# A change to a kernel

A Trainium2 kernel in raw Bass. Each change is traced through the code before it is run; then its result is given, and at the end why.

## The inputs

From the reference program:

~~~python
kernel_name = 'mk_seq_preln_d1_jaxref_r8_5d7cf7'
~~~

The reference program's inputs, by name, type and shape:

~~~text
L0_attn_hidden_states: float32 [32, 256, 128]
L0_attn_Wq: float32 [128, 128]
L0_attn_Wk: float32 [128, 128]
L0_attn_Wv: float32 [128, 128]
L0_attn_Wg: float32 [128, 128]
L0_attn_Wo: float32 [128, 128]
L0_attn_lepe_w: float32 [128, 1, 5]
L0_attn_lepe_b: float32 [128]
L0_ffn_kernel: bfloat16 [128, 128]
L0_ffn_input_scale: float32 [1]
L0_ffn_kernel_scale: float32 [1]
L0_ffn_bias: bfloat16 [128]
~~~

## The kernel

This version passes the check below. Parts that the changes do not touch are left out, as marked.

~~~python
from contextlib import ExitStack
import concourse.bass as bass
from concourse import mybir
P = 128
D = 128
B, S = 32, 256
H, DK = 8, 16
HALF = DK // 2
TAPS = 5
EPS = 1e-5
ROPE_BASE = 10000.0
TPB = S // P
BPU = 2
TPU = TPB * BPU
U = B // BPU
W = TPU * P
NW = D + H
LAG = 4
NX = 4
F32 = mybir.dt.float32
BF16 = mybir.dt.bfloat16
F8 = mybir.dt.float8e4
I32 = mybir.dt.int32
ALU = mybir.AluOpType
ACT = mybir.ActivationFunctionType
def live(u):
    return 0 <= u < U
def reach(k):
    off = k - TAPS // 2
    return max(0, -off), min(S, S - off)
def count(u, back=0):
    return min(u - back, U - 1) + 1
def build(nc, x, wq, wk, wv, wg, wo, lepe_w, lepe_b, ffn_w, s_in, s_k, ffn_b,
          cos_c, sin_c, ident_c, mask_c, out):
    ctx = ExitStack()
    with ctx:
        def sb(name, shape, dt=F32):
            return ctx.enter_context(nc.sbuf_tensor(name, shape, dt))
        def sem(name):
            return ctx.enter_context(nc.semaphore(name))
        cos_t = sb("cos_t", [P, TPB, 2 * D])
        sin_t = sb("sin_t", [P, TPB, 2 * D])
        ident = sb("ident", [P, P])
        identb = sb("identb", [P, P], BF16)
        mask = sb("mask", [P, NW])
        w_raw = sb("w_raw", [P, 5, D])
# ... lines 47 to 53 left out
        fwq = sb("fwq", [P, D], BF16)
        fb = sb("fb", [P, D], BF16)
        sc = sb("sc", [P, 2])
        rsc = sb("rsc", [P, 2])
        ysc = sb("ysc", [P, 1])
        small = sb("small", [P, 2], I32)
        qv = sb("qv", [P, W])
        qe = sb("qe", [P, W])
# ... lines 62 to 81 left out
        acc = sb("acc", [P, 2, BPU, S])
        outer = sb("outer", [P, 2, BPU, S])
        den = sb("den", [P, TPU, H])
        rden = sb("rden", [P, TPU, H])
        t1 = sb("t1", [P, 2, TPU, D])
        t2 = sb("t2", [P, W])
        oT = sb("oT", [P, 2, W])
        x2 = sb("x2", [P, 3, TPU, D])
        st2 = sb("st2", [P, 2, BPU, 6])
        ve2 = sb("ve2", [P, 2, TPU])
        nm2 = sb("nm2", [P, 2, TPU])
        rs2 = sb("rs2", [P, 2, TPU])
        nmr2 = sb("nmr2", [P, 2, TPU])
        h2 = sb("h2", [P, 2, TPU, D], BF16)
        q8 = sb("q8", [P, 2, W], F8)
        q16 = sb("q16", [P, W], BF16)
        yb = sb("yb", [P, 2, TPU, D], BF16)
        yc = sb("yc", [P, 2, TPU, D], BF16)
        ob = sb("ob", [P, 2, TPU, D])
        p_num = ctx.enter_context(nc.psum_tensor("p_num", [P, TPU, 2 * D], F32))
        bank = [ctx.enter_context(nc.psum_tensor(f"bank{n}", [P, W], F32)) for n in range(2, 8)]
        p_qk = [b[:].rearrange("p (a h d) -> p a h d", a=TPB, h=2) for b in (bank[2], bank[0])]
        p_v = bank[5][:].rearrange("p (t d) -> p t d", t=TPU)
        p_kv = bank[2][:, 0:BPU * NW].rearrange("p (j e) -> p j e", j=BPU)
        p_h2T = bank[5][:, 0:W // 2].bitcast(BF16)
        p_hT = bank[5]
        p_proj = bank[4][:].rearrange("p (t d) -> p t d", t=TPU)
        p_gT = bank[4]
        p_vT = bank[3][:].rearrange("p (j s) -> p j s", j=BPU)
        p_t1T = bank[1]
        p_qT = bank[1]
        p_y = bank[5]
        x_in = [sem(f"x_in{n}") for n in range(NX)]
        w_in = sem("w_in")
        rope_in = sem("rope_in")
        c_in = sem("c_in")
        ob_free = [sem(f"ob_free{n}") for n in range(2)]
        setup_pe = sem("setup_pe")
        w_ready = sem("w_ready")
        proj_ready = sem("proj_ready")
        rounding = [sem(f"rounding{n}") for n in range(N_ROUNDING)]
        w_chain = sem("w_chain")
        const_set = sem("const_set")
        bf16_ready = sem("bf16_ready")
        stats1_done = sem("stats1_done")
        ve1_done = sem("ve1_done")
        pow1_done = sem("pow1_done")
        nmr1_done = sem("nmr1_done")
        h_done = sem("h_done")
        hT_filled = sem("hT_filled")
        hT_done = sem("hT_done")
        qk_filled = [sem(f"qk_filled{j}") for j in range(BPU)]
        v_filled = sem("v_filled")
        v_done = sem("v_done")
        rope_done = [sem(f"rope_done{j}") for j in range(BPU)]
        qk_done = [sem(f"qk_done{j}") for j in range(BPU)]
        vT_filled = sem("vT_filled")
        tap2_done = sem("tap2_done")
# ... lines 140 to 148 left out
        rden_done = sem("rden_done")
        t1_done = sem("t1_done")
        t1T_filled = sem("t1T_filled")
        t2_done = sem("t2_done")
        gT_filled = sem("gT_filled")
        oT_done = sem("oT_done")
        proj_filled = sem("proj_filled")
        x2_done = sem("x2_done")
        stats2_done = sem("stats2_done")
        ve2_done = sem("ve2_done")
        pow2_done = sem("pow2_done")
        nmr2_done = sem("nmr2_done")
        h2_done = sem("h2_done")
        h2T_filled = sem("h2T_filled")
        q8_done = sem("q8_done")
        y_filled = sem("y_filled")
        yb_done = sem("yb_done")
        yc_done = sem("yc_done")
        ob_done = sem("ob_done")
        x_v = x.rearrange("(u j) (a p) d -> u p (j a) d", j=BPU, p=P)
        out_v = out.rearrange("(u j) (a p) d -> u p (j a) d", j=BPU, p=P)
        block = ctx.enter_context(nc.Block())
        @block.sync
        def _(sp):
            def load_x(u):
                if not live(u):
                    return
                if u >= NX:
                    sp.wait_ge(x2_done, count(u, NX))
                sp.dma_start(xs[:, u % NX], x_v[u]).then_inc(x_in[u % NX], 16)
            def store(u):
                if not live(u):
                    return
                sp.wait_ge(ob_done, count(u))
                sp.dma_start(out_v[u], ob[:, u % 2]).then_inc(ob_free[u % 2], 16)
            load_x(0)
            sp.dma_start(ident[:], ident_c).then_inc(w_in, 16)
            sp.dma_start(w_raw[:, 4], wo).then_inc(w_in, 16)
            for dst, src in ((cos_t[:], cos_c), (sin_t[:], sin_c)):
                sp.dma_start(dst, src).then_inc(rope_in, 16)
            load_x(1)
            for dst, src in ((conv_w[:], lepe_w.rearrange("c a k -> c (a k)")),
                             (conv_b[:], lepe_b.rearrange("(c a) -> c a", a=1)),
                             (mask[:], mask_c),
                             (fw[:], ffn_w),
                             (fb[:], ffn_b.rearrange("(a c) -> a c", a=1).broadcast_to([P, D])),
                             (sc[:, 0:1], s_in.rearrange("(a c) -> a c", a=1).broadcast_to([P, 1])),
                             (sc[:, 1:2], s_k.rearrange("(a c) -> a c", a=1).broadcast_to([P, 1]))):
                sp.dma_start(dst, src).then_inc(c_in, 16)
            for t in range(1, U + LAG):
                load_x(t + 1)
                store(t - 4)
            for n in range(2):
                sp.wait_ge(ob_free[n], 16 + 16 * (U // 2))
        @block.scalar
        def _(act):
            for n, w in enumerate((wq, wk, wv, wg)):
                act.dma_start(w_raw[:, n], w).then_inc(w_in, 16)
            act.wait_ge(const_set, 1)
            nc.scalar.activation(scratch[:], minus_half[:, 0:1], ACT.Identity)
            def var_eps1(u):
                s = u % 2
                act.wait_ge(stats1_done, count(u))
                if u >= 2:
                    act.wait_ge(nmr1_done, count(u, 2))
                stats = st1[:, s].rearrange("p b (a k) -> p (b a) k", k=3)
                nc.scalar.activation(nm1[:, s], stats[:, :, 1], ACT.Copy, scale=-1.0)
                nc.scalar.activation(ve1[:, s], stats[:, :, 2], ACT.Identity, scale=1.0 / D,
                                     bias=eps[:, 0:1]).then_inc(ve1_done, 1)
            def norm1(u):
                s = u % 2
                act.wait_ge(nmr1_done, count(u))
                if u >= 2:
                    act.wait_ge(hT_filled, count(u, 2))
                for t in range(TPU):
                    last = nc.scalar.activation(h[:, s, t], xs[:, u % NX, t], ACT.Identity, scale=rs1[:, s, t:t + 1],
                                                bias=nmr1[:, s, t:t + 1])
                last.then_inc(h_done, 1)
            def move_hT(u):
                s = u % 3
                act.wait_ge(hT_filled, count(u))
                if u >= 3:
                    act.wait_ge(gT_filled, count(u, 3))
                    act.wait_ge(num_filled, count(u, 3))
                for j in range(BPU):
                    last = nc.scalar.activation(hT[:, s, j * S:(j + 1) * S], p_hT[:, j * S:(j + 1) * S], ACT.Copy,
                                                accum_out=hsum[:, s, j:j + 1])
                last.then_inc(hT_done, 1)
            def move_v(u):
                act.wait_ge(v_filled, count(u))
                if u >= 3:
                    act.wait_ge(kv_filled, count(u, 3))
                nc.scalar.activation(v[:, u % 3, :, 0:D], p_v, ACT.Copy).then_inc(v_done, 1)
            def conv_outer(u):
                lo, hi = reach(ACT_TAP)
                off = ACT_TAP - TAPS // 2
                act.wait_ge(vT_filled, count(u))
                if u == 0:
                    act.wait_ge(c_in, 16 * N_LOADS)
                if u >= 2:
                    act.wait_ge(acc_done, count(u, 2))
                nc.scalar.activation(outer[:, u % 2, :, lo:hi], p_vT[:, :, lo + off:hi + off], ACT.Copy,
                                     scale=conv_w[:, ACT_TAP:ACT_TAP + 1]).then_inc(outer_done, 1)
            def conv_middle(u):
                act.wait_ge(vT_filled, count(u))
                if u == 0:
                    act.wait_ge(c_in, 16 * N_LOADS)
                if u >= 2:
                    act.wait_ge(t2_done, count(u, 2))
                nc.scalar.activation(acc[:, u % 2], p_vT, ACT.Identity, scale=conv_w[:, TAPS // 2:TAPS // 2 + 1],
                                     bias=conv_b[:, 0:1]).then_inc(tap2_done, 1)
            def move_qT(u):
                act.wait_ge(qT_filled, count(u))
                if u >= 2:
                    act.wait_ge(num_filled, count(u, 2))
                nc.scalar.activation(qT[:, u % 2], p_qT[:], ACT.Copy).then_inc(qT_done, 1)
            def var_eps2(u):
                s = u % 2
                act.wait_ge(stats2_done, count(u))
                if u >= 2:
                    act.wait_ge(nmr2_done, count(u, 2))
                stats = st2[:, s].rearrange("p b (a k) -> p (b a) k", k=3)
                nc.scalar.activation(nm2[:, s], stats[:, :, 1], ACT.Copy, scale=-1.0)
                nc.scalar.activation(ve2[:, s], stats[:, :, 2], ACT.Identity, scale=1.0 / D,
                                     bias=eps[:, 0:1]).then_inc(ve2_done, 1)
            def norm2(u):
                s = u % 2
                act.wait_ge(nmr2_done, count(u))
                if u >= 2:
                    act.wait_ge(h2T_filled, count(u, 2))
                for t in range(TPU):
                    last = nc.scalar.activation(h2[:, s, t], x2[:, u % 3, t], ACT.Identity, scale=rs2[:, s, t:t + 1],
                                                bias=nmr2[:, s, t:t + 1])
                last.then_inc(h2_done, 1)
            def quantise_if_small(u, is_small):
                with act.If(is_small == 1):
                    act.wait_ge(h2T_filled, count(u))
                    act.nop(nofuse=True)
                    nc.scalar.activation(q8[:, u % 2], p_h2T, ACT.Copy, scale=rsc[:, 0:1],
                                         saturate=False).then_inc(q8_done, 1)
            def move_y(u):
                act.wait_ge(y_filled, count(u))
                if u >= 2:
                    act.wait_ge(yc_done, count(u, 2))
                nc.scalar.activation(yb[:, u % 2], p_y[:].rearrange("p (t d) -> p t d", t=TPU), ACT.Copy,
                                     scale=ysc[:, 0:1]).then_inc(yb_done, 1)
            var_eps1(0)
            norm1(0)
            move_hT(0)
            var_eps1(1)
            norm1(1)
            move_v(0)
            var_eps1(2)
# ... lines 302 to 354 left out
            var_eps1(15)
            norm2(11)
            move_v(14)
            move_qT(13)
            quantise_if_small(11, is_small)
            conv_middle(14)
            conv_outer(14)
            norm1(15)
            move_y(11)
            move_qT(14)
            move_hT(15)
            var_eps2(12)
            norm2(12)
            move_v(15)
            conv_outer(15)
            conv_middle(15)
            move_qT(15)
            quantise_if_small(12, is_small)
            var_eps2(13)
            move_y(12)
            norm2(13)
            quantise_if_small(13, is_small)
            var_eps2(14)
            move_y(13)
            norm2(14)
            var_eps2(15)
            quantise_if_small(14, is_small)
            move_y(14)
            norm2(15)
            quantise_if_small(15, is_small)
            move_y(15)
        @block.gpsimd
        def _(pool):
            nc.gpsimd.memset(minus_half[:], -0.5)
            nc.gpsimd.memset(eps[:], EPS)
            for n in range(2):
                nc.gpsimd.memset(ob[:, n, 0, 0:1], 0.0).then_inc(ob_free[n], 16)
            nc.gpsimd.memset(w_v[:, D:NW], 0.0)
            nc.gpsimd.memset(v[:, :, :, D:NW], 1.0).then_inc(const_set, 1)
            pool.wait_ge(const_set, 1)
            def pow1(u):
                s = u % 2
                pool.wait_ge(ve1_done, count(u))
                if u >= 2:
                    pool.wait_ge(h_done, count(u, 2))
                nc.gpsimd.tensor_tensor(rs1[:, s], ve1[:, s], minus_half[:], ALU.pow).then_inc(pow1_done, 1)
                pool.wait_ge(pow1_done, count(u))
                nc.gpsimd.tensor_tensor(nmr1[:, s], nm1[:, s], rs1[:, s], ALU.mult).then_inc(nmr1_done, 1)
            def pow2(u):
                s = u % 2
                pool.wait_ge(ve2_done, count(u))
                if u >= 2:
                    pool.wait_ge(h2_done, count(u, 2))
                nc.gpsimd.tensor_tensor(rs2[:, s], ve2[:, s], minus_half[:], ALU.pow).then_inc(pow2_done, 1)
                pool.wait_ge(pow2_done, count(u))
                nc.gpsimd.tensor_tensor(nmr2[:, s], nm2[:, s], rs2[:, s], ALU.mult).then_inc(nmr2_done, 1)
            def add_rope(u, j):
                pool.wait_ge(rope_done[j], count(u))
                if u >= 2:
                    pool.wait_ge(kv_filled, count(u, 2))
                    pool.wait_ge(qT_filled, count(u, 2))
                nc.gpsimd.tensor_tensor(
                    qk[:, u % 2, j].rearrange("p q t d -> p t q d"),
                    rc[:, j].rearrange("p a h (q d) -> p (a h) q d", q=2),
                    rs[:, j].rearrange("p a h (q d) -> p (a h) q d", q=2), ALU.add).then_inc(qk_done[j], 1)
            def sum_outer(u):
                s = u % 2
                lo, hi = reach(ACT_TAP)
                pool.wait_ge(outer_done, count(u))
                pool.wait_ge(tap_done[-1], count(u))
                part = acc[:, s, :, lo:hi]
                nc.gpsimd.tensor_tensor(part, part, outer[:, s, :, lo:hi], ALU.add).then_inc(acc_done, 1)
            def add_bias(u):
                s = u % 2
                pool.wait_ge(yb_done, count(u))
                nc.gpsimd.tensor_tensor(yc[:, s], yb[:, s], fb[:].unsqueeze(1).to_broadcast([P, TPU, D]),
                                        ALU.add).then_inc(yc_done, 1)
            def final_sum(u):
                s = u % 2
                pool.wait_ge(yc_done, count(u))
                pool.wait_ge(ob_free[s], 16 * (u // 2) + 16)
                nc.gpsimd.tensor_tensor(ob[:, s], x2[:, u % 3], yc[:, s], ALU.add).then_inc(ob_done, 1)
            pow1(0)
            pow1(1)
# ... lines 439 to 454 left out
            for t in range(6, 15):
# ... lines 456 to 459 left out
                add_bias(t - 5)
                final_sum(t - 5)
                pow2(t - 4)
            add_rope(12, 1)
            add_rope(12, 0)
            sum_outer(12)
            pow1(14)
            add_bias(10)
            final_sum(10)
            add_rope(13, 1)
            add_rope(13, 0)
# ... lines 471 to 473 left out
            add_rope(14, 1)
            add_rope(14, 0)
            add_bias(11)
            final_sum(11)
            pow2(12)
            sum_outer(14)
            add_rope(15, 1)
            add_rope(15, 0)
            pow2(13)
            sum_outer(15)
            add_bias(12)
            final_sum(12)
            pow2(14)
            add_bias(13)
            final_sum(13)
            pow2(15)
            add_bias(14)
            final_sum(14)
            add_bias(15)
            final_sum(15)
        @block.vector
        def _(dve):
            links = [0]
            def link(ins):
                links[0] += 1
                ins.then_inc(w_chain, 1)
                dve.wait_ge(w_chain, links[0])
            def set_up_projections():
                dve.wait_ge(setup_pe, 1)
                pw = p_num[:, 0:2, :].rearrange("p t d -> p (t d)").rearrange("p (w d) -> p w d", w=4)
                for n in range(2):
                    nc.vector.tensor_copy(w_qk[:, :, n].rearrange("p a (h f) -> p a h f", h=H),
                                          pw[:, n].rearrange("p (h a f) -> p a h f", h=H, a=2))
                nc.vector.tensor_copy(w_v[:, 0:D], pw[:, 2])
                nc.vector.tensor_copy(w_g[:], pw[:, 3])
                nc.vector.tensor_copy(w_o[:], p_num[:, 2, 0:D]).then_inc(proj_ready, 1)
            def set_up_ffn():
                dve.wait_ge(c_in, 16 * N_LOADS)
                nc.vector.tensor_copy(identb[:], ident[:]).then_inc(bf16_ready, 1)
                link(nc.vector.reciprocal(rsc[:], sc[:]))
                nc.vector.tensor_tensor(ysc[:], sc[:, 0:1], sc[:, 1:2], ALU.mult)
                link(nc.vector.tensor_tensor(qr[:, 0:1], rsc[:, 0:1], rsc[:, 0:1], ALU.mult))
                link(nc.vector.tensor_scalar(small[:, 0:1], qr[:, 0:1], SMALL ** 2, 1.0, ALU.is_le, ALU.mult))
                link(nc.vector.tensor_scalar(qv[:, 0:D], fw[:], rsc[:, 1:2], None, ALU.mult))
                round_e4m3fn(fwq[:], D, lambda n, ins: link(ins))
                nc.vector.tensor_copy(qe[:, 0:1], ysc[:]).then_inc(w_ready, 1)
            def round_e4m3fn(dst, cols, link_nth):
                val, e, r, n = (b[:, 0:cols] for b in (qv, qe, qr, qn))
                link_nth(0, nc.vector.tensor_scalar(e.bitcast(I32), val.bitcast(I32), 0x7F800000, None,
                                                    ALU.bitwise_and))
                link_nth(1, nc.vector.tensor_scalar(e, e, 2.0 ** -6, 1.5 * 2.0 ** 20, ALU.max, ALU.mult))
                link_nth(2, nc.vector.tensor_tensor(r, val, e, ALU.add))
                link_nth(3, nc.vector.tensor_tensor(r, r, e, ALU.subtract))
                link_nth(4, nc.vector.tensor_tensor(n, r, r, ALU.mult))
                link_nth(5, nc.vector.tensor_scalar(n, n, 448.0 ** 2, 3e38, ALU.is_gt, ALU.mult))
                link_nth(6, nc.vector.tensor_scalar(n, n, 3e38, 0.0, ALU.mult, ALU.mult))
                link_nth(7, nc.vector.tensor_tensor(dst, r, n, ALU.add))
            def quantise_if_wide(u, is_small):
                def link_nth(n, ins):
                    ins.then_inc(rounding[n], 1)
                    dve.wait_ge(rounding[n], count(u))
                    dve.nop(nofuse=True)
                with dve.If(is_small == 0):
                    dve.wait_ge(h2T_filled, count(u))
                    dve.nop(nofuse=True)
                    link_nth(8, nc.vector.tensor_scalar(qv[:], p_h2T, rsc[:, 0:1], None, ALU.mult))
                    round_e4m3fn(q16[:], W, link_nth)
                    nc.vector.tensor_copy(qe[:, 0:1], rsc[:, 0:1]).then_inc(q8_done, 1)
            def stats1(u):
                s = u % 2
                dve.wait_ge(x_in[u % NX], (u // NX) * 16 + 16)
                if u >= 2:
                    dve.wait_ge(ve1_done, count(u, 2))
                for b in range(BPU):
                    pair = xs[:, u % NX, TPB * b:TPB * (b + 1)].rearrange("p a d -> p d a")
                    last = nc.vector.bn_stats(st1[:, s, b], pair)
                last.then_inc(stats1_done, 1)
            def rope(u, j):
                dve.wait_ge(qk_filled[j], count(u))
                if u >= 1:
                    dve.wait_ge(qk_done[j], count(u, 1))
                nc.vector.tensor_tensor(rc[:, j], p_qk[j], cos_t[:].rearrange("p a (h d) -> p a h d", h=2),
                                        ALU.mult)
                nc.vector.tensor_tensor(rs[:, j], p_qk[j][:, :, ::-1, :],
                                        sin_t[:].rearrange("p a (h d) -> p a h d", h=2),
                                        ALU.mult).then_inc(rope_done[j], 1)
            def conv_tap(u, n):
                k = DVE_TAPS[n]
# ... lines 562 to 569 left out
                nc.vector.scalar_tensor_tensor(out=part, in0=p_vT[:, :, lo + off:hi + off],
                                               scalar=conv_w[:, k:k + 1], in1=part, op0=ALU.mult,
                                               op1=ALU.add).then_inc(tap_done[n], 1)
            def mask_kv(u):
                s = u % 2
                dve.wait_ge(kv_filled, count(u))
                if u == 0:
                    dve.wait_ge(c_in, 16 * N_LOADS)
                if u >= 2:
                    dve.wait_ge(num_filled, count(u, 2))
                nc.vector.tensor_tensor(kvs[:, s], p_kv, mask[:].unsqueeze(1).to_broadcast([P, BPU, NW]),
                                        ALU.mult).then_inc(kvs_done, 1)
            def invert(u):
                dve.wait_ge(num_filled, count(u))
                nc.vector.tensor_scalar(den[:], p_num[:, :, D:NW], float(S), None, ALU.add).then_inc(den_done, 1)
                dve.wait_ge(den_done, count(u))
                nc.vector.reciprocal(rden[:], den[:]).then_inc(rden_done, 1)
            def divide(u):
                dve.wait_ge(rden_done, count(u))
                if u >= 2:
                    dve.wait_ge(t1T_filled, count(u, 2))
                nc.vector.tensor_tensor(t1[:, u % 2].rearrange("p t (h e) -> p t h e", h=H),
                                        p_num[:, :, 0:D].rearrange("p t (h e) -> p t h e", h=H),
                                        rden[:].unsqueeze(3).to_broadcast([P, TPU, H, DK]),
                                        ALU.mult).then_inc(t1_done, 1)
            def add_lepe(u):
                dve.wait_ge(t1T_filled, count(u))
                dve.wait_ge(acc_done, count(u))
                nc.vector.tensor_tensor(t2[:], p_t1T[:], acc[:, u % 2].rearrange("p j s -> p (j s)"),
                                        ALU.add).then_inc(t2_done, 1)
            def gate(u):
                dve.wait_ge(t2_done, count(u))
                dve.wait_ge(gT_filled, count(u))
                if u >= 2:
                    dve.wait_ge(proj_filled, count(u, 2))
                nc.vector.tensor_tensor(oT[:, u % 2], p_gT[:], t2[:], ALU.mult).then_inc(oT_done, 1)
            def residual(u):
                dve.wait_ge(proj_filled, count(u))
                if u >= 3:
                    dve.wait_ge(ob_done, count(u, 3))
                nc.vector.tensor_tensor(x2[:, u % 3], p_proj, xs[:, u % NX], ALU.add).then_inc(x2_done, 1)
            def stats2(u):
                s = u % 2
                dve.wait_ge(x2_done, count(u))
                if u >= 2:
                    dve.wait_ge(ve2_done, count(u, 2))
                for b in range(BPU):
                    pair = x2[:, u % 3, TPB * b:TPB * (b + 1)].rearrange("p a d -> p d a")
                    last = nc.vector.bn_stats(st2[:, s, b], pair)
                last.then_inc(stats2_done, 1)
# ... lines 620 to 716 left out
            divide(14)
            quantise_if_wide(12, is_small)
            residual(13)
            conv_tap(15, 0)
            stats2(13)
            add_lepe(14)
            conv_tap(15, 1)
            mask_kv(15)
            conv_tap(15, 2)
            gate(14)
            invert(15)
            divide(15)
            quantise_if_wide(13, is_small)
            residual(14)
            stats2(14)
            add_lepe(15)
            gate(15)
            quantise_if_wide(14, is_small)
            residual(15)
            stats2(15)
            quantise_if_wide(15, is_small)
        @block.tensor
        def _(pe):
            pe.wait_ge(w_in, 16 * 6)
            for n in range(4):
                nc.tensor.transpose(p_num[:, n // 2, (n % 2) * D:(n % 2 + 1) * D], w_raw[:, n], ident[:])
            nc.tensor.transpose(p_num[:, 2, 0:D], w_raw[:, 4], ident[:]).then_inc(setup_pe, 1)
            def qk_tile(u, q_or_k, t):
                a = t % TPB
                return qk[:, u % 2, t // TPB, q_or_k, 2 * a:2 * a + 2].rearrange("p h d -> p (h d)")
            def wait_freed(freed):
                for semaphore, unit in freed:
                    pe.wait_ge(semaphore, unit + 1)
            def transpose_h(u, *freed):
                pe.wait_ge(h_done, count(u))
                wait_freed(freed)
                for t in range(TPU):
                    last = nc.tensor.transpose(p_hT[:, t * P:(t + 1) * P], h[:, u % 2, t], ident[:])
                last.then_inc(hT_filled, 1)
            def project_qk(u, j, *freed):
                pe.wait_ge(hT_done, count(u))
                if u == 0:
                    pe.wait_ge(proj_ready, 1)
                wait_freed(freed)
                for a in range(TPB):
                    t = TPB * j + a
                    last = nc.tensor.matmul(p_qk[j][:, a].rearrange("p h d -> p (h d)"),
                                            hT[:, u % 3, t * P:(t + 1) * P],
                                            w_qk[:].rearrange("p a q d -> p (a q d)"), start=True, stop=True)
                last.then_inc(qk_filled[j], 1)
            def project_v(u, *freed):
                pe.wait_ge(hT_done, count(u))
                if u == 0:
                    pe.wait_ge(proj_ready, 1)
                wait_freed(freed)
                for t in range(TPU):
                    last = nc.tensor.matmul(p_v[:, t], hT[:, u % 3, t * P:(t + 1) * P], w_v[:, 0:D], start=True, stop=True)
                last.then_inc(v_filled, 1)
            def project_g(u, *freed):
                pe.wait_ge(hT_done, count(u))
                if u == 0:
                    pe.wait_ge(proj_ready, 1)
                wait_freed(freed)
                nc.tensor.matmul(p_gT[:], w_g[:], hT[:, u % 3], start=True, stop=True).then_inc(gT_filled, 1)
            def transpose_v(u, *freed):
                pe.wait_ge(v_done, count(u))
                wait_freed(freed)
                for t in range(TPU):
                    a = t % TPB
                    last = nc.tensor.transpose(p_vT[:, t // TPB, a * P:(a + 1) * P], v[:, u % 3, t, 0:D], ident[:])
                last.then_inc(vT_filled, 1)
            def transpose_q(u, *freed):
                pe.wait_ge(qk_done[0], count(u))
                pe.wait_ge(qk_done[1], count(u))
                wait_freed(freed)
                for t in range(TPU):
                    last = nc.tensor.transpose(p_qT[:, t * P:(t + 1) * P], qk_tile(u, 0, t), ident[:])
                last.then_inc(qT_filled, 1)
            def key_value(u, *freed):
                pe.wait_ge(qk_done[0], count(u))
                pe.wait_ge(qk_done[1], count(u))
                pe.wait_ge(v_done, count(u))
                if u == 0:
                    pe.wait_ge(const_set, 1)
                wait_freed(freed)
                for t in range(TPU):
                    last = nc.tensor.matmul(p_kv[:, t // TPB], qk_tile(u, 1, t), v[:, u % 3, t],
                                            start=(t % TPB == 0), stop=(t % TPB == TPB - 1))
                last.then_inc(kv_filled, 1)
            def sum_v(u, *freed):
                pe.wait_ge(hT_done, count(u))
                if u == 0:
                    pe.wait_ge(const_set, 1)
                    pe.wait_ge(proj_ready, 1)
                wait_freed(freed)
                for j in range(BPU):
                    nc.tensor.matmul(p_num[:, TPB * j:TPB * (j + 1), 0:NW],
                                     hsum[:, u % 3, j:j + 1].to_broadcast([P, P]),
                                     w_v[:].unsqueeze(1).to_broadcast([P, TPB, NW]), start=True, stop=False)
            def attend(u):
                pe.wait_ge(qT_done, count(u))
                pe.wait_ge(kvs_done, count(u))
                for t in range(TPU):
                    last = nc.tensor.matmul(p_num[:, t, 0:NW], qT[:, u % 2, t * P:(t + 1) * P],
                                            kvs[:, u % 2, t // TPB], start=False, stop=(t % TPB == TPB - 1))
                last.then_inc(num_filled, 1)
            def transpose_t1(u, *freed):
                pe.wait_ge(t1_done, count(u))
                wait_freed(freed)
                for t in range(TPU):
                    last = nc.tensor.transpose(p_t1T[:, t * P:(t + 1) * P], t1[:, u % 2, t], ident[:])
                last.then_inc(t1T_filled, 1)
            def project_o(u, *freed):
                pe.wait_ge(oT_done, count(u))
                wait_freed(freed)
                for t in range(TPU):
                    last = nc.tensor.matmul(p_proj[:, t], oT[:, u % 2, t * P:(t + 1) * P], w_o[:], start=True, stop=True)
                last.then_inc(proj_filled, 1)
            def transpose_h2(u, *freed):
                pe.wait_ge(h2_done, count(u))
                wait_freed(freed)
                if u == 0:
                    pe.wait_ge(bf16_ready, 1)
                for t in range(TPU):
                    last = nc.tensor.transpose(p_h2T[:, t * P:(t + 1) * P], h2[:, u % 2, t], identb[:])
                last.then_inc(h2T_filled, 1)
            def ffn(u, is_small, *freed):
                pe.wait_ge(q8_done, count(u))
                wait_freed(freed)
                pe.nop(nofuse=True)
                def products(q):
                    for t in range(TPU):
                        last = nc.tensor.matmul(p_y[:, t * P:(t + 1) * P], q[:, t * P:(t + 1) * P], fwq[:],
                                                start=True, stop=True)
                    last.then_inc(y_filled, 1)
                with pe.If(is_small == 1):
                    products(q8[:, u % 2])
                with pe.If(is_small == 0):
                    products(q16)
            transpose_h(0)
            project_qk(0, 1)
            project_qk(0, 0)
            project_v(0, (hT_done, 0))
            project_g(0)
            transpose_v(0)
            transpose_h(1, (v_done, 0))
            key_value(0, (rope_done[0], 0))
            transpose_q(0)
            sum_v(0)
            project_qk(1, 1, (rope_done[1], 0))
            project_v(1, (hT_done, 1))
            attend(0)
# ... lines 869 to 871 left out
            transpose_t1(0, (qT_done, 0))
            sum_v(1, (t1_done, 0))
            project_v(2, (hT_done, 2))
            project_qk(2, 1, (rope_done[1], 1))
# ... lines 876 to 936 left out
            sum_v(13, (t1_done, 12))
            ffn(11, is_small, (q8_done, 11))
            attend(13)
            project_o(12, (oT_done, 12))
            transpose_q(14, (qT_done, 13))
            key_value(14, (rope_done[0], 14))
            transpose_h(15, (yb_done, 11))
            project_g(13, (x2_done, 12))
            transpose_t1(13, (qT_done, 14))
            project_qk(15, 1, (rope_done[1], 14))
            project_qk(15, 0, (kvs_done, 14))
            sum_v(14, (t1_done, 13))
            project_v(15, (hT_done, 15))
            attend(14)
            transpose_v(15, (tap_done[-1], 14))
            project_o(13, (oT_done, 13))
            transpose_h2(12, (v_done, 15))
            transpose_q(15, (t2_done, 13))
            key_value(15, (rope_done[0], 15))
            transpose_t1(14, (qT_done, 15))
            sum_v(15, (t1_done, 14))
            ffn(12, is_small, (q8_done, 12))
            project_g(14, (x2_done, 13))
            attend(15)
            project_o(14, (oT_done, 14))
            transpose_h2(13, (yb_done, 12))
            transpose_t1(15, (t2_done, 14))
            ffn(13, is_small, (q8_done, 13))
            project_g(15, (x2_done, 14))
            project_o(15, (oT_done, 15))
            transpose_h2(14, (yb_done, 13))
            ffn(14, is_small, (q8_done, 14))
            transpose_h2(15, (yb_done, 14))
            ffn(15, is_small, (q8_done, 15))
N_LOADS = 7
DVE_TAPS = (1, 3, 0)
ACT_TAP = 4
N_ROUNDING = 9
SMALL = 21.0
_INS = ["L0_attn_hidden_states", "L0_attn_Wq", "L0_attn_Wk", "L0_attn_Wv", "L0_attn_Wg", "L0_attn_Wo",
        "L0_attn_lepe_w", "L0_attn_lepe_b", "L0_ffn_kernel", "L0_ffn_input_scale", "L0_ffn_kernel_scale",
        "L0_ffn_bias"]
def shape_constants():
    import numpy as np
    f32 = np.float32
    inv = (1.0 / np.float32(ROPE_BASE) ** (np.arange(0, DK, 2, dtype=f32) / np.float32(DK))).astype(f32)
    ang = np.arange(S, dtype=f32)[:, None] * inv[None, :]
    tab = ang.reshape(TPB, P, 1, HALF).transpose(1, 0, 2, 3)
    tab = np.broadcast_to(tab, (P, TPB, 2 * H, HALF)).reshape(P, TPB, D)
    cos, sin = np.cos(tab).astype(f32), np.sin(tab).astype(f32)
    cos_c = np.concatenate([cos, cos], axis=-1)
    sin_c = np.concatenate([-sin, sin], axis=-1)
    row_head = (np.arange(D) % (D // 2)) // HALF
    col_head = np.arange(D) // DK
    scale = f32(DK) ** f32(-0.5)
    mask = (row_head[:, None] == col_head[None, :]).astype(f32) * scale
    hmask = (row_head[:, None] == np.arange(H)[None, :]).astype(f32) * scale
    return {"cos": cos_c, "sin": sin_c, "ident": np.eye(P, dtype=f32),
            "mask": np.concatenate([mask, hmask], axis=1)}
def kernel(**inputs):
# ... lines 997 to 1003 left out
    for name, a in named:
        arrays[f"in_{name}_dram"] = a
        args.append(nc.dram_tensor(f"in_{name}_dram", a.shape, _mybir.dt.from_np(a.dtype), kind="ExternalInput").ap())
    args.append(nc.dram_tensor("out_dram", (B, S, D), F32, kind="ExternalOutput").ap())
# ... lines 1008 to 1011 left out
~~~

## The check

Each version is built for the chip and then run in the instruction-level simulator with its race detector on. The run must end, and the outputs must be finite and agree with the reference within bounds. A version can fail by a data race, a semaphore race, a deadlock, NaN or inf, wrong values, a read of memory that it has not written, or a refusal by the build. The simulator fills memory that was never written with NaN and refuses most reads of bytes that still belong to an earlier tile.

## Change 1, to the kernel above

~~~diff
--- before.py
+++ after.py
@@ -16,6 +16,7 @@
 W = TPU * P
 NW = D + H
 LAG = 4
+LAST = U - 1
 NX = 4
 F32 = mybir.dt.float32
 BF16 = mybir.dt.bfloat16
@@ -165,6 +166,13 @@
         yb_done = sem("yb_done")
         yc_done = sem("yc_done")
         ob_done = sem("ob_done")
+        end_h2_done = [sem(f"end_h2_done{j}") for j in range(BPU)]
+        end_h2T_filled = [sem(f"end_h2T_filled{j}") for j in range(BPU)]
+        end_q8_done = [sem(f"end_q8_done{j}") for j in range(BPU)]
+        end_y_filled = [sem(f"end_y_filled{j}") for j in range(BPU)]
+        end_yb_done = [sem(f"end_yb_done{j}") for j in range(BPU)]
+        end_yc_done = [sem(f"end_yc_done{j}") for j in range(BPU)]
+        end_ob_done = [sem(f"end_ob_done{j}") for j in range(BPU)]
         x_v = x.rearrange("(u j) (a p) d -> u p (j a) d", j=BPU, p=P)
         out_v = out.rearrange("(u j) (a p) d -> u p (j a) d", j=BPU, p=P)
         block = ctx.enter_context(nc.Block())
@@ -177,7 +185,7 @@
                     sp.wait_ge(x2_done, count(u, NX))
                 sp.dma_start(xs[:, u % NX], x_v[u]).then_inc(x_in[u % NX], 16)
             def store(u):
-                if not live(u):
+                if not 0 <= u < LAST:
                     return
                 sp.wait_ge(ob_done, count(u))
                 sp.dma_start(out_v[u], ob[:, u % 2]).then_inc(ob_free[u % 2], 16)
@@ -198,8 +206,12 @@
             for t in range(1, U + LAG):
                 load_x(t + 1)
                 store(t - 4)
-            for n in range(2):
-                sp.wait_ge(ob_free[n], 16 + 16 * (U // 2))
+            for j in range(BPU):
+                sp.wait_ge(end_ob_done[j], 1)
+                half = slice(TPB * j, TPB * (j + 1))
+                sp.dma_start(out_v[LAST][:, half], ob[:, LAST % 2, half]).then_inc(ob_free[LAST % 2], 16)
+            sp.wait_ge(ob_free[0], 16 + 16 * (U // 2))
+            sp.wait_ge(ob_free[LAST % 2], 16 + 16 * (U // 2) + 16)
         @block.scalar
         def _(act):
             for n, w in enumerate((wq, wk, wv, wg)):
@@ -280,6 +292,26 @@
                     last = nc.scalar.activation(h2[:, s, t], x2[:, u % 3, t], ACT.Identity, scale=rs2[:, s, t:t + 1],
                                                 bias=nmr2[:, s, t:t + 1])
                 last.then_inc(h2_done, 1)
+            def end_norm2():
+                s = LAST % 2
+                act.wait_ge(nmr2_done, count(LAST))
+                act.wait_ge(h2T_filled, count(LAST, 2))
+                for t in range(TPB):
+                    last = nc.scalar.activation(h2[:, s, t], x2[:, LAST % 3, t], ACT.Identity,
+                                                scale=rs2[:, s, t:t + 1], bias=nmr2[:, s, t:t + 1])
+                last.then_inc(end_h2_done[0], 1)
+            def end_quantise(j, is_small):
+                with act.If(is_small == 1):
+                    act.wait_ge(end_h2T_filled[j], 1)
+                    act.nop(nofuse=True)
+                    nc.scalar.activation(q8[:, LAST % 2, j * S:(j + 1) * S], p_h2T[:, j * S:(j + 1) * S], ACT.Copy,
+                                         scale=rsc[:, 0:1], saturate=False).then_inc(end_q8_done[j], 1)
+            def end_move_y():
+                half = slice(TPB, TPU)
+                act.wait_ge(end_y_filled[1], 1)
+                act.wait_ge(yc_done, count(LAST, 2))
+                nc.scalar.activation(yb[:, LAST % 2, half], p_num[:, half, 0:D], ACT.Copy,
+                                     scale=ysc[:, 0:1]).then_inc(end_yb_done[1], 1)
             def quantise_if_small(u, is_small):
                 with act.If(is_small == 1):
                     act.wait_ge(h2T_filled, count(u))
@@ -380,9 +412,10 @@
             var_eps2(15)
             quantise_if_small(14, is_small)
             move_y(14)
-            norm2(15)
-            quantise_if_small(15, is_small)
-            move_y(15)
+            end_norm2()
+            end_quantise(0, is_small)
+            end_quantise(1, is_small)
+            end_move_y()
         @block.gpsimd
         def _(pool):
             nc.gpsimd.memset(minus_half[:], -0.5)
@@ -489,8 +522,6 @@
             pow2(15)
             add_bias(14)
             final_sum(14)
-            add_bias(15)
-            final_sum(15)
         @block.vector
         def _(dve):
             links = [0]
@@ -528,6 +559,42 @@
                 link_nth(5, nc.vector.tensor_scalar(n, n, 448.0 ** 2, 3e38, ALU.is_gt, ALU.mult))
                 link_nth(6, nc.vector.tensor_scalar(n, n, 3e38, 0.0, ALU.mult, ALU.mult))
                 link_nth(7, nc.vector.tensor_tensor(dst, r, n, ALU.add))
+            def end_norm2():
+                s = LAST % 2
+                dve.wait_ge(nmr2_done, count(LAST))
+                dve.wait_ge(h2T_filled, count(LAST, 2))
+                for t in range(TPB, TPU):
+                    last = nc.vector.tensor_scalar(h2[:, s, t], x2[:, LAST % 3, t], rs2[:, s, t:t + 1],
+                                                   nmr2[:, s, t:t + 1], ALU.mult, ALU.add)
+                last.then_inc(end_h2_done[1], 1)
+            def end_quantise_if_wide(is_small):
+                def link_nth(n, ins):
+                    ins.then_inc(rounding[n], 1)
+                    dve.wait_ge(rounding[n], count(LAST))
+                    dve.nop(nofuse=True)
+                with dve.If(is_small == 0):
+                    dve.wait_ge(end_h2T_filled[0], 1)
+                    dve.wait_ge(end_h2T_filled[1], 1)
+                    dve.nop(nofuse=True)
+                    link_nth(8, nc.vector.tensor_scalar(qv[:], p_h2T, rsc[:, 0:1], None, ALU.mult))
+                    round_e4m3fn(q16[:], W, link_nth)
+                    for j in range(BPU):
+                        nc.vector.tensor_copy(qe[:, j:j + 1], rsc[:, 0:1]).then_inc(end_q8_done[j], 1)
+            def end_half(j):
+                s, half = LAST % 2, slice(TPB * j, TPB * (j + 1))
+                if j == 0:
+                    dve.wait_ge(end_y_filled[j], 1)
+                    dve.wait_ge(yc_done, count(LAST, 2))
+                    nc.vector.tensor_scalar(yb[:, s, half], p_num[:, half, 0:D], ysc[:, 0:1], None,
+                                            ALU.mult).then_inc(end_yb_done[j], 1)
+                dve.wait_ge(end_yb_done[j], 1)
+                dve.wait_ge(ob_done, count(LAST, 2))
+                nc.vector.tensor_tensor(yc[:, s, half], yb[:, s, half], fb[:].unsqueeze(1).to_broadcast([P, TPB, D]),
+                                        ALU.add).then_inc(end_yc_done[j], 1)
+                dve.wait_ge(end_yc_done[j], 1)
+                dve.wait_ge(ob_free[s], 16 * (LAST // 2) + 16)
+                nc.vector.tensor_tensor(ob[:, s, half], x2[:, LAST % 3, half], yc[:, s, half],
+                                        ALU.add).then_inc(end_ob_done[j], 1)
             def quantise_if_wide(u, is_small):
                 def link_nth(n, ins):
                     ins.then_inc(rounding[n], 1)
@@ -734,7 +801,10 @@
             quantise_if_wide(14, is_small)
             residual(15)
             stats2(15)
-            quantise_if_wide(15, is_small)
+            end_norm2()
+            end_quantise_if_wide(is_small)
+            end_half(0)
+            end_half(1)
         @block.tensor
         def _(pe):
             pe.wait_ge(w_in, 16 * 6)
@@ -840,6 +910,25 @@
                 for t in range(TPU):
                     last = nc.tensor.transpose(p_h2T[:, t * P:(t + 1) * P], h2[:, u % 2, t], identb[:])
                 last.then_inc(h2T_filled, 1)
+            def end_transpose_h2(j, *freed):
+                pe.wait_ge(end_h2_done[j], 1)
+                wait_freed(freed)
+                for t in range(TPB * j, TPB * (j + 1)):
+                    last = nc.tensor.transpose(p_h2T[:, t * P:(t + 1) * P], h2[:, LAST % 2, t], identb[:])
+                last.then_inc(end_h2T_filled[j], 1)
+            def end_ffn(j, is_small):
+                pe.wait_ge(end_q8_done[j], 1)
+                pe.wait_ge(t1_done, count(LAST))
+                pe.nop(nofuse=True)
+                def products(q):
+                    for t in range(TPB * j, TPB * (j + 1)):
+                        last = nc.tensor.matmul(p_num[:, t, 0:D], q[:, t * P:(t + 1) * P], fwq[:],
+                                                start=True, stop=True)
+                    last.then_inc(end_y_filled[j], 1)
+                with pe.If(is_small == 1):
+                    products(q8[:, LAST % 2])
+                with pe.If(is_small == 0):
+                    products(q16)
             def ffn(u, is_small, *freed):
                 pe.wait_ge(q8_done, count(u))
                 wait_freed(freed)
@@ -966,8 +1055,10 @@
             project_o(15, (oT_done, 15))
             transpose_h2(14, (yb_done, 13))
             ffn(14, is_small, (q8_done, 14))
-            transpose_h2(15, (yb_done, 14))
-            ffn(15, is_small, (q8_done, 15))
+            end_transpose_h2(0, (yb_done, 14))
+            end_transpose_h2(1, (yb_done, 14))
+            end_ffn(0, is_small)
+            end_ffn(1, is_small)
 N_LOADS = 7
 DVE_TAPS = (1, 3, 0)
 ACT_TAP = 4
~~~

### Trace

1. Hunks in order.
 - `LAST = 15`.
 - Seven pairs of `end_*` semaphores.
 - `store` stops at unit 14. Sync then issues two half stores of `ob[:, 1]`, with final waits on `ob_free`.
 - ACT: `end_norm2` (h2 tiles 0, 1), `end_quantise(j)` (halves of `p_h2T`, `q8`), `end_move_y` (`p_num` tiles 2, 3 to `yb`).
 - Pool: `add_bias(15)` and `final_sum(15)` removed.
 - DVE: `end_norm2` (tiles 2, 3), `end_quantise_if_wide`, `end_half(j)`.
 - PE: `end_transpose_h2(j)` into bank[5], `end_ffn(j)` into `p_num`.

2. Semaphore arithmetic at the store side. `ob_free[1]` starts at 16 from the memset, and units 1, 3, ..., 13 give seven stores, so 16 + 112 = 128. `end_half` waits for `16 * (LAST // 2) + 16` = 128, exactly the state after store(13). The two half stores add 32, giving 160, and the last wait is 16 + 128 + 16 = 160. `ob_free[0]` gets eight stores, 144, matching its wait. Could the first half store's increments meet the 128 wait of `end_half(1)` early? That store waits on `end_ob_done[0]`, which follows the DVE wait for 128 in `end_half(0)`, so the count was already complete.

3. Removed increments. `ob_done`, `yb_done`, `yc_done`, `h2_done`, `h2T_filled`, `q8_done` and `y_filled` now end at 15. Printed readers: `store(14)` needs `ob_done` 15, given by `final_sum(14)`; the freed pair `(yb_done, 14)` needs 15, given by `move_y(14)`; `count(LAST, 2)` = min(13, 15) + 1 = 14. None printed needs 16.

4. Deadlock question. DVE `end_norm2` needs `nmr2_done` 16, from `pow2(15)`, which stands before `add_bias(14)` on Pool and needs `ve2_done` 16. ACT `var_eps2(15)` gives that before `quantise_if_small(14)`, and `stats2(15)` precedes DVE `end_norm2`. PE runs both transposes before `end_ffn(0)`, and neither transpose needs an ffn result of unit 15. On the small path, ACT ends with `end_move_y`, which needs `end_y_filled[1]`, reached from `end_q8_done[1]` on ACT earlier. On the wide path DVE increments both `end_q8_done`. No cycle appears.

5. Slot reuse in SBUF.
 - `h2[:, 1]` last held unit 13; both engines wait `h2T_filled` 14.
 - `q8[:, 1]` was read by `ffn(13)`, issued on PE before the end transposes. The Trainium skill's TensorE page says matmuls complete in program order, so `end_h2T_filled` implies that read is over.
 - `yb[:, 1]`: `yc_done` 14 on both engines covers `add_bias(13)`.
 - `yc[:, 1]`: `ob_done` 14 covers `final_sum(13)`.
 - `x2` slot 0 was written by `residual(15)`; the statistics chain to `nmr2_done` orders ACT after it.
 - `rs2` is written before `pow2_done`, which Pool awaits before the `nmr2` product, so `nmr2_done` covers both scalars.

6. Chains inside `end_half`. `yb` write, wait `end_yb_done[j]`, `yc` write, wait `end_yc_done[j]`, `ob` write: each DVE read after a DVE write has its semaphore. For j = 1, `end_yb_done[1]` comes from ACT. Half 1 writes `ob[:, 1, 2:4]` while the DMA reads `ob[:, 1, 0:2]`, disjoint bytes.

7. PSUM for the products. `p_num` is [128, 4, 256] fp32, 4 KiB, two banks: tiles 0, 1 in the first, tiles 2, 3 in the second. `pe.wait_ge(t1_done, count(LAST))` is 16, after `divide(15)`, the last reader of `p_num`, itself after `invert(15)`. `end_ffn(1)` writes the second bank while DVE reads the first for half 0, so banks differ. Each `start=True` product is a single one, so clearing bits does no harm. ACT reads the second bank after `end_y_filled[1]`; nothing writes there later.

8. PSUM for the transposes. `p_h2T = bank[5][:, 0:W // 2].bitcast(BF16)` is 512 bf16 columns, 1 KiB, all inside one 2 KiB bank. Half 0 is bytes 0 to 511, half 1 is bytes 512 to 1023, on all 128 partitions. Before the first transpose, `(yb_done, 14)` frees `p_y`. On the small path, ACT reads half 0 after `act.wait_ge(end_h2T_filled[0], 1)`. Is the PE's half 1 write ordered against that read? `end_transpose_h2(1, (yb_done, 14))` waits only on `end_h2_done[1]`, raised by DVE, and on `yb_done` 15, already met. ACT `end_quantise(0)` waits only for half 0. No semaphore joins the two.

9. Trial of the schedule. ACT and DVE start their norms together on `nmr2_done` 16. If DVE ends near ACT, PE issues four transposes back to back. The increment for half 0 fires after the second, and ACT may start reading bank[5] while transposes 2 and 3 write bank[5]. The Trainium skill's PSUM page says a TensorE write and a ScalarE read in one bank and quadrant at once raise a collision, disjoint columns included, and that guarding must be by bank. The old code had one `h2T_filled` after all four tiles, so PE was done with the bank first.

10. Does the wide path show it too? `end_quantise_if_wide` waits on both fills before the DVE read, so there it does not occur. The choice rests on `is_small`, set by the drawn scale: SMALL = 21 means an input scale of at least 1/21. The value is not printed; a scale near one would take the small path.

11. How strictly banks are checked. In the passing code `conv_outer(14)` on ACT and `conv_tap` on DVE both read `p_vT`; parts of `conv_tap` are left out, so whether they are ordered cannot be settled. That pair is read against read in any case; the new pair is a write against a read.

12. Operands. DVE `tensor_scalar` with two fp32 [P, 1] scalars is legal. ACT and DVE read PSUM and write SBUF; PE uses q8 with bf16 `fwq` as in `ffn`. Fourteen more semaphores stay under the 256 on the core, of which some are reserved, and SBUF does not grow.

13. Weighing. Values, counts and slots close. The one place left open is bank[5]: PE writes half 1 with nothing ordering it against ACT's read of half 0. The forecast is a bank conflict reported as a race. The doubt is whether the detector compares whole banks or only bytes, since the bytes are disjoint, and whether the small path is taken.

Verdict before the run: it fails with a data race (chance of passing: 42 in 100).

### Result

The version failed with a data race.

~~~text
PsumBankConflict: PSUM bank conflict (core 0): Activation READ(bank7) and the earlier PE WRITE(bank7) both use PSUM bank 7, partitions 0-31, and nothing orders them: the earlier instruction is PE instruction #753 and engine Activation is only synchronized with PE instructions through #751.
Prior Instruction I-4030 :  PE Matmult out=[dt.bfloat16@bank7_set+384:[[1024, 128], [1, 128]]] in=[dt.bfloat16@identb_set:[[128, 128], [1, 128]], dt.bfloat16@h2_set+896:[[1024, 128], [1, 128]]] start_tensor_calc=True stop_tensor_calc=True is_transpose=True tile_size=(128, 128) tile_position=(0, 0)  update:S[end_h2T_filled1]++1
Current Instruction I-866 : ACT Activation out=[dt.float8e4@q8_set+512:[[1024, 128], [1, 256]]] in=[dt.bfloat16@bank7_set:[[1024, 128], [1, 256]], 0, dt.float32@rsc_set:[[2, 128], [1, 1]], 0] func=ActivationFunctionType.Copy  update:S[end_q8_done0]++1
~~~

## Trying a fix

Step 8 found this fault: the Activation READ(bank7) is `end_quantise(0)`, which raises `end_q8_done0`, and PE #753, output offset 384, is the last transpose of half 1. The reader is synchronized only through #751. It must wait for both fills of that bank.

~~~diff
--- before.py
+++ after.py
@@ -303,5 +303,6 @@
             def end_quantise(j, is_small):
                 with act.If(is_small == 1):
-                    act.wait_ge(end_h2T_filled[j], 1)
+                    for filled in end_h2T_filled:
+                        act.wait_ge(filled, 1)
                     act.nop(nofuse=True)
                     nc.scalar.activation(q8[:, LAST % 2, j * S:(j + 1) * S], p_h2T[:, j * S:(j + 1) * S], ACT.Copy,
~~~

Both fills precede either ACT read, and PE writes nothing more to `bank[5]`, so the conflict closes. The fills depend only on the two norms and `yb_done` 15, which ACT gives earlier, so no cycle arises. The products use one `p_num` bank per half, each read by one engine. What remains is a fault hidden behind the first, in the half stores, the `end_half` chain or the left-out lines; this seems unlikely. Chance of passing: 90 in 100.

The patched version passed the check.

The run confirms that waiting for both fills clears the report, though the patched version was not run on a chip. It cures the fault and gives up the overlap of ACT's half 0 copy with PE's half 1 transposes; the other splits stay. "It must wait for both fills of that bank" is too strong: a free bank for half 1 would also serve. The wide path, already waiting for both, is not proven.

## Why change 1 failed

The deciding rule is bank-wide ordering: a TensorE write and another engine's read of one PSUM bank need an order between them even where their bytes are disjoint. The report names bank 7 and partitions 0-31, and the Trainium skill's PSUM page gives the rule by bank and quadrant; here both accesses cover all 128 partitions.

In the passing kernel `last.then_inc(h2T_filled, 1)` followed all four transposes, so ACT read after the PE had finished.

A chip would be harmed too when the accesses overlap: that page measured `PSUM_COLLISION` and wrong data read, disjoint columns included. Not run on a chip.

The trace in hindsight. Step 8 decided it, by asking whether the half 1 write is ordered against ACT's read of half 0; step 9 supplied the bank rule. One premise of step 9 is wrong: the two norms do not start together on `nmr2_done` 16, because ACT runs `quantise_if_small(14, is_small)` and `move_y(14)` between `var_eps2(15)` and `end_norm2()`, while DVE goes to its `end_norm2()` straight after `stats2(15)`. The conclusion of step 9 stands, since a DVE half that is ready by then still lets the PE issue the four transposes back to back.

The result settles both doubts of step 13: the detector reports a shared bank even where the bytes are disjoint, and the small path ran, since the current instruction is the ACT copy into `q8`. Step 10 had left `is_small` to a guess about the drawn scale. The pass of the patched version agrees with the recount in steps 2 to 4 and with the slot and chain arguments of steps 5 to 7, as far as the small path uses them.

To carry over. When one semaphore over a whole PSUM tile is split into per-part semaphores, check whether the parts share a bank and a quadrant: where they do, a reader on another engine that is released by the first part must still be ordered against the TensorE writes of the later parts.
